# A change to a kernel

A Trainium2 kernel in raw Bass. Each change is traced through the code before it is run; then its result is given, and at the end why.

## The inputs

The reference program's inputs, by name, type and shape:

~~~text
x: float32 [32, 128, 128]
cond_1024: float32 [32, 128]
L0_cond_W_z: float32 [128, 128]
L0_cond_U_z: float32 [128, 128]
L0_cond_C_z: float32 [128, 128]
L0_cond_b_z: float32 [128]
L0_cond_W_r: float32 [128, 128]
L0_cond_U_r: float32 [128, 128]
L0_cond_C_r: float32 [128, 128]
L0_cond_b_r: float32 [128]
L0_cond_W: float32 [128, 128]
L0_cond_U: float32 [128, 128]
L0_cond_C: float32 [128, 128]
L0_cond_b: float32 [128]
L1_cond_router_w: float32 [8, 128]
L1_cond_router_t_w: float32 [8, 128]
L1_cond_router_bias: float32 [8]
L1_cond_sw1: float32 [256, 128]
L1_cond_sw3: float32 [256, 128]
L1_cond_sw2: float32 [128, 256]
L1_cond_rw1: float32 [8, 64, 128]
L1_cond_rw2: float32 [8, 128, 64]
L2_cond_base_up: float32 [128, 128]
L2_cond_base_down: float32 [128, 128]
L2_cond_ln_gamma: float32 [128]
L2_cond_ln_beta: float32 [128]
L2_cond_W1: float32 [128, 128]
L2_cond_bias1: float32 [128]
L2_cond_W2: float32 [128, 4096]
L2_cond_bias2: float32 [4096]
L3_cond_Wx: float32 [128, 128]
L3_cond_Wh: float32 [128, 128]
L3_cond_b: float32 [128]
~~~

## The kernel

This version passes the check below. Parts that the changes do not touch are left out, as marked.

~~~python
import concourse.bass as bass
from concourse import mybir
from contextlib import ExitStack
B, T, D = 32, 128, 128
NE, HR, HS = 8, 64, 256
R = 8
ST = 8
NC = T // ST
CB = ST * B
GB = 16
ROUTER_EPS = 1e-9
LN_EPS = 1e-5
EULER = 2.718281828459045
V_R, V_Z, V_H, V_T, V_B, V_END = 0, 128, 256, 384, 392, 520
G_COND = 0
G_C = 96
G_W = G_C + 392
G_U = G_W + 384
G_END = G_U + 384
M_SW1, M_SW3, M_RW1, M_SW2, M_RW2, M_RT, M_RB = 0, 256, 512, 1024, 1280, 1792, 1800
M_END = M_RB + 16
A_DOWN, A_UP, A_W1, A_GAMMA, A_BETA, A_BIAS1, A_BIAS2, A_WX, A_WH = 0, 128, 256, 384, 385, 386, 387, 419, 547
A_END = A_WH + 128
K_ID, K_HOT, K_MASK, K_LT = 0, 128, 128 + CB, 128 + CB + GB
K_END = K_LT + NE * NE
A1, B1, A2, B2 = range(4)
def recurrent_stack_kernel(nc, x_t, gru_pack, add_rows, cond_nat, moe_pack, ada_pack, w2_pack, const_pack, out_t):
    f32, bf16, f32r = mybir.dt.float32, mybir.dt.bfloat16, mybir.dt.float32r
    ALU, ACT, AX = mybir.AluOpType, mybir.ActivationFunctionType, mybir.AxisListType
    ctx = ExitStack()
    with ctx:
        def sb(name, shape, dt=f32):
            return ctx.enter_context(nc.sbuf_tensor(name, shape, dt))
        def bank(name):
            return ctx.enter_context(nc.psum_tensor(name, [128, 512], f32))
        def sem(name):
            return ctx.enter_context(nc.semaphore(name))
# ... lines 38 to 41 left out
        ada = sb("ada", [128, A_END])
# ... lines 43 to 45 left out
        hot = sb("hot", [96, CB], bf16)
        vparts = sb("vparts", [96, V_END], bf16)
        vres = sb("vres", [96, V_END])
        vtop = sb("vtop", [96, V_END], bf16)
        gate_hi, gate_lo = sb("gate_hi", [128, 3 * D], f32r), sb("gate_lo", [128, 3 * D], f32r)
        up_hi, up_lo = sb("up_hi", [128, M_SW2], f32r), sb("up_lo", [128, M_SW2], f32r)
        x_hi, x_lo = sb("x_hi", [128, CB], f32r), sb("x_lo", [128, CB], f32r)
        x0_hi, x0_lo = sb("x0_hi", [128, CB], f32r), sb("x0_lo", [128, CB], f32r)
        filler = sb("filler", [128, 256], bf16)
        adapt = sb("adapt", [128, 4, B, R])
        adapt_t = sb("adapt_t", [128, 2, 2, 128])
        u_scaled = sb("u_scaled", [128, 3 * D])
        table_load = sb("table_load", [1, 1])
# ... lines 59 to 67 left out
        x1 = sb("x1", [128, CB])
# ... lines 69 to 82 left out
        mid = sb("mid", [128, CB])
# ... lines 84 to 86 left out
        ps_a, ps_b, ps_c = bank("ps_a"), bank("ps_b"), bank("ps_c")
        s_cond_w, s_gru, s_rows, s_cond, s_moe, s_ada, s_const, s_h30 = (
            sem(n) for n in ("cond_weights_loaded", "gru_loaded", "rows_loaded", "cond_loaded", "moe_loaded",
                             "ada_loaded", "const_loaded", "rnn_start_loaded"))
# ... lines 91 to 96 left out
            "v_middle_ready", "gate_w_high", "gate_w_low", "up_w_high_half", "up_w_low_half", "filler_ready"))
        ln_dve, ln_pow, ln_tp = sem("ln_dve"), sem("ln_rsqrt_done"), sem("ln_transposed")
        c_ready, h2_mm, h2_ready = (sem(n) for n in ("ln_out_ready", "ada_hidden_mm", "ada_hidden_ready"))
        w_mm, w_out, t_mm, t_out, u_ready = (sem(n) for n in (
            "adapter_mm", "adapter_ready", "adapter_transposed", "adapter_t_ready", "u_scaled_ready"))
        LN_VAR, LN_OUT = 6, 7
        t_term_mm, t_term_ready = sem("t_term_mm"), sem("t_term_ready")
        r_mm, z_mm, c_mm = sem("reset_mm"), sem("update_mm"), sem("cand_mm")
        r_ready, z_ready, cand_ready = sem("reset_ready"), sem("update_ready"), sem("cand_ready")
        rh_ready, take_ready, h_ready = (sem(n) for n in ("reset_h_ready", "take_ready", "h_ready"))
        n_mm, n_ready = sem("rnn_mm"), sem("rnn_ready")
        x_hi_ready, x_lo_ready, x0_hi_ready, x0_lo_ready = (sem(n) for n in ("x_high", "x_low", "x0_high", "x0_low"))
        x0_ready, router_mm, neg_ready, exp_ready, sum_ready, gate_chain, gates_ready = (sem(n) for n in (
            "x0_ready", "router_mm", "neg_logits_ready", "exp_ready", "exp_plus_one_ready", "gates_chain",
            "gates_ready"))
        sw1_mm, sw3_mm, sig_ready, sa_ready, shared_ready = (sem(n) for n in (
            "sw1_mm", "sw3_mm", "sigmoid_ready", "silu_ready", "shared_hidden_ready"))
        even_ready = sem("even_gates_ready")
        wide_ready = sem("gates_wide_half")
        rw1_mm, gelu_ready, gate_tp, hid_ready = (sem(n) for n in (
            "rw1_mm_half", "gelu_half", "gates_transposed_half", "hidden_half"))
        moe_mm, x1_ready = sem("moe_out_mm"), sem("x1_ready")
        u_mm, um_ready, pre_mm, mid_ready = (sem(n) for n in (
            "u_mm", "u_masked", "mid_pre_mm", "mid_ready"))
        v_product_mm, vm_ready, ada_mm, x2_ready, y_ready = (sem(n) for n in (
            "v_mm_done", "v_masked", "adapter_out_mm", "x2_ready", "y_ready"))
# ... lines 123 to 127 left out
        def cols(s, n=1):
            return slice(s * B, (s + n) * B)
# ... lines 130 to 135 left out
        def wide(a):
            return a.unsqueeze(2).broadcast_to([128, 2, NE])
        MOE_BANKS, RNN_BANKS = (ps_a, ps_z[1]), (ps_n, ps_a)
        def has(c, lag):
            return not isinstance(c, int) or 0 <= c - lag < NC
        FIRST_LOOP, LAST_LOOP = 5, 14
        LAST = NC - 1
        HALF = (slice(0, CB // 2), slice(CB // 2, CB))
        HG = CB // 4
        ADAPTER_MM = (0, 0, 0, 0, 2, 3, 2, 2, 2, 3, 2, 4, 2, 4, 2, 4)
        EVACUATE = ((0, 4, 0), (0, 6, 0), (0, 7, 0), (1, 0, 0))
        WARM_START, WARM_SPLIT, WARM = 16, 22, ((4, 5), (0, 3), (1, 2))
        GATE_STEPS, OTHER = 17, 13
        RNN_EARLY = 3
        def RNN_STEP(c, s):
            return c * ST + (s + RNN_EARLY - 3 * ST)
        def run_iterations(iteration, eng):
            for c in range(FIRST_LOOP):
                iteration(c // 2, c % 2)
            with eng.Fori(0, (LAST_LOOP + 1 - FIRST_LOOP) // 2) as i:
                iteration(i + FIRST_LOOP // 2, 1)
                iteration(i + (FIRST_LOOP + 1) // 2, 0)
            iteration(LAST // 2, LAST % 2)
        def need(eng, semaphore, count):
            if not isinstance(count, int) or count > 0:
                eng.wait_ge(semaphore, count)
        def of_parity(h, p, lag):
            return h + (p - lag) // 2 + 1
# ... lines 164 to 175 left out
            def iteration(h, p):
                c = 2 * h + p
                if has(c, -1) and not (isinstance(c, int) and c == 0):
                    sp.wait_ge(x0_ready, c)
                    sp.dma_start(xin[1 - p][:, :], x_t[:, bass.ds(c * CB + CB, CB)]).then_inc(x_loaded[1 - p], 16)
                if has(c, 3):
                    sp.wait_ge(y_ready, c - 2)
                    sp.dma_start(out_t[:, bass.ds((c - 3) * CB, CB)], yout[1 - p][:, :]).then_inc(y_stored[1 - p], 16)
# ... lines 184 to 193 left out
        def _(pool):
            def low_x(k, p):
                pool.wait_ge(x_hi_ready, k + 1)
                pool.tensor_tensor(x_lo[:, :], xin[p][:, :], x_hi[:, :].bitcast(f32),
                                   ALU.subtract).then_inc(x_lo_ready, 1)
# ... lines 199 to 212 left out
            pool.tensor_tensor(gate_lo[:, :], gru[:, G_W:G_U], gate_hi[:, :].bitcast(f32),
                               ALU.subtract).then_inc(gate_lo_ready, 1)
            def iteration(h, p):
                c = 2 * h + p
                if has(c, 1):
                    pool.wait_ge(neg_ready, c)
                    pool.tensor_tensor(expneg[:, 0, :], euler[:, :], neglog[:, :], ALU.pow).then_inc(exp_ready, 1)
                    pool.wait_ge(exp_ready, c)
                    pool.tensor_tensor(expneg[:, 1, :], expneg[:, 0, :], ones_wide[:, :], ALU.add).then_inc(sum_ready, 1)
                if has(c, 0) and has(c, -1):
                    low_x(c + 1, 1 - p)
                if has(c, 1):
                    pool.wait_ge(gate_chain, (c - 1) * (GATE_STEPS - 1) + OTHER + 1)
                    pool.tensor_tensor(even_gates, chosen, wide(other), ALU.mult).then_inc(even_ready, 1)
                if has(c, 3):
                    pool.wait_ge(x2_ready, c - 2)
                    pool.wait_ge(n_ready, c * ST - 2 * ST)
                    need(pool, y_stored[1 - p], 16 * of_parity(h, p, 5))
# ... lines 231 to 241 left out
        def _(pe):
            mm = nc.tensor.matmul
            def keep_warm(n, bank_of_zeros=ps_n):
                for _ in range(n):
                    mm(bank_of_zeros[:, 0:256], filler[:, 0:128], filler[:, :], start=True, stop=True)
# ... lines 247 to 256 left out
            def high_product(out, w, s_hi, first):
                mm(out, w, s_hi, start=first, stop=False, skip_group_check=True)
            def high_products(out, w_hi, w_lo, s_hi, first):
                high_product(out, w_hi, s_hi, first)
                high_product(out, w_lo, s_hi, False)
            def low_product(out, w_hi, s_lo):
                return mm(out, w_hi, s_lo, start=False, stop=True, skip_group_check=True)
            def per_batch_terms(out, v, first):
                mm(out, vparts[:, v:v + 128], hot[:, :], start=first, stop=False, skip_group_check=True)
            def project_low(out, n):
                low_product(out, gate_hi[:, n * 128:(n + 1) * 128], x_lo[:, :])
            def gate_u(n):
                return u_scaled[:, n * 128:(n + 1) * 128]
            def project_r_terms(p):
                per_batch_terms(ps_rh[1 - p][:, 0:CB], V_R, True)
            def project_r(c, p):
                pe.wait_ge(x_hi_ready, c + 2)
                per_batch_terms(ps_rh[1 - p][:, CB:2 * CB], V_H, False)
                high_products(ps_rh[1 - p][:, 0:CB], gate_hi[:, 0:D], gate_lo[:, 0:D], x_hi[:, :], False)
            def project_h(p):
                w = slice(2 * D, 3 * D)
                high_products(ps_rh[1 - p][:, CB:2 * CB], gate_hi[:, w], gate_lo[:, w], x_hi[:, :], False)
            def project_rh_low(c, p):
                pe.wait_ge(x_lo_ready, c + 2)
                project_low(ps_rh[1 - p][:, 0:CB], 0)
                project_low(ps_rh[1 - p][:, CB:2 * CB], 2)
            def project_z(p):
                out, w = ps_z[1 - p][:, 0:CB], slice(D, 2 * D)
                per_batch_terms(out, V_Z, True)
                high_products(out, gate_hi[:, w], gate_lo[:, w], x_hi[:, :], False)
                project_low(out, 1)
            def adapter_mm(part_rank):
                m, r = divmod(part_rank, R)
                bank_m = (ps_a, ps_b, ps_c, ps_a)[m]
                if part_rank == 0:
                    pe.wait_ge(h2_ready, 1)
                if r == 0:
                    pe.wait_ge(s_w2[m], 16)
                if part_rank == 3 * R:
                    pe.wait_ge(w_out, 1)
                last = mm(bank_m[:, r * B:(r + 1) * B], w2[:, m, r, :], adah[:, 1, :], start=True, stop=True)
                if r == R - 1:
                    last.then_inc(w_mm, 1)
            def setup(c, s, slot):
# ... lines 301 to 309 left out
                if (c, s, slot) == (0, 7, 0):
                    pe.wait_ge(v_ready, 4)
                    pe.wait_ge(w_out, 2)
                    for k in range(2):
                        last = mm(ps_b[:, k * NE:(k + 1) * NE], hot[:, k * 128:(k + 1) * 128],
                                  vparts[:, V_T:V_T + NE], start=True, stop=True)
                    last.then_inc(t_term_mm, 1)
                if (c, s, slot) == (1, 1, 0):
                    pe.wait_ge(w_out, 4)
                    for k, m in enumerate((A1, B2)):
                        for g in range(2):
                            last = nc.tensor.transpose(ps_a[:, (2 * k + g) * 128:(2 * k + g + 1) * 128],
                                                       adapt[:, m, g * GB:(g + 1) * GB, :], ident)
                    last.then_inc(t_mm, 1)
            def group(t, g):
                return t.rearrange("p (t b) -> p t b", b=B)[:, :, g * GB:(g + 1) * GB]
            def down_product(c):
                pe.wait_ge(x1_ready, c - 1)
                mm(ps_a[:, 0:CB], ada[:, A_DOWN:A_DOWN + D], x1[:, :], start=True, stop=False, skip_group_check=True)
            def low_rank(part, src, done):
                for g in range(2):
                    last = mm(ps_a[:, CB + g * 128:CB + (g + 1) * 128], adapt[:, part, g * GB:(g + 1) * GB, :],
                              group(src[:, :], g), start=False, stop=True, skip_group_check=True)
                last.then_inc(done, 1)
            def u_product():
                low_rank(A2, x1, u_mm)
            def v_product():
                low_rank(B1, mid, v_product_mm)
            def add_low_rank(c, masked, k, done):
                pe.wait_ge(masked, c - 1)
                for g in range(2):
                    last = mm(group(ps_a[:, 0:CB], g), adapt_t[:, k, g, :], proj[:, g], start=False, stop=True,
                              skip_group_check=True)
                last.then_inc(done, 1)
            def up_product_of_mid(c):
                pe.wait_ge(mid_ready, c - 1)
                mm(ps_a[:, 0:CB], ada[:, A_UP:A_UP + D], mid[:, :], start=True, stop=False, skip_group_check=True)
            def router(c, p):
                pe.wait_ge(x0_ready, c)
                if isinstance(c, int) and c == 1:
                    pe.wait_ge(s_moe, 16)
                    pe.wait_ge(t_term_ready, 1)
                for k in range(2):
                    last = mm(ps_b[:, k * NE:(k + 1) * NE], x0[1 - p][:, k * 128:(k + 1) * 128],
                              moe[:, M_RT:M_RT + NE], start=True, stop=True)
                last.then_inc(router_mm, 1)
            def up_high(out, part, k):
                w = slice(k * 128, (k + 1) * 128)
                high_products(out[:, part * CB:(part + 1) * CB], up_hi[:, w], up_lo[:, w], x0_hi[:, :], part == 0)
            def up_low(out, part, k):
                return low_product(out[:, part * CB:(part + 1) * CB], up_hi[:, k * 128:(k + 1) * 128], x0_lo[:, :])
            def gates_by_row(half):
                out, wide = (ps_c, ps_b)[half], gates_wide[half]
                for k in range(2):
                    for tile in range(2):
                        last = nc.tensor.transpose(
                            out[:, k * CB + tile * 128:k * CB + (tile + 1) * 128],
                            wide[:, tile, 2 * k:2 * k + 2, :], ident)
                last.then_inc(gate_tp, 1)
            def moe_down(k, half, banks=(ps_a, ps_a)):
                col, src = (M_SW2 + k * 128, shared[:, k]) if k < 2 else (M_RW2 + (k - 2) * 128, hid[:, k - 2])
                part = slice(half * 128, (half + 1) * 128)
                first = k == 0 and (half == 0 or banks[0] is not banks[1])
                return mm(banks[half][:, part], moe[:, col:col + 128], src[:, part], start=first,
                          stop=(k == 5), skip_group_check=True)
            def slot_a(h, p, c, s):
# ... lines 376 to 382 left out
                if has(c, 2):
                    if s == 5:
                        need(pe, n_ready, c * ST - 2 * ST)
                        rnn_bias(slice(0, CB))
                    if s == 0:
                        moe_down(5, 1).then_inc(moe_mm, 1)
                    if s == 1:
                        u_product()
                    if s == 3:
                        v_product()
                if has(c, 1):
                    if s == 0:
                        router(c, p)
                    if s == 1:
                        pe.wait_ge(x0_lo_ready, c)
                        up_low(ps_c, 0, 0)
                    if s == 2:
                        up_low(ps_b, 0, 2)
                        up_high(ps_b, 1, 3)
                        up_low(ps_b, 1, 3).then_inc(sw3_mm, 1)
                    if s == 3:
                        pe.wait_ge(sa_ready, c)
                        high_product(ps_c[:, 0:CB], up_hi[:, 4 * D:5 * D], x0_hi[:, :], True)
                    if s == 4:
                        pe.wait_ge(shared_ready, c)
                        up_high(ps_b, 0, 6)
                        up_high(ps_b, 1, 7)
                        up_low(ps_b, 0, 6)
                    if s == 6:
# ... lines 412 to 419 left out
            def rnn_step(q, k, step, out=ps_n):
                before = rnn[q][:, cols(k - 1)] if k else rnn[1 - q][:, cols(ST - 1)]
                need(pe, n_ready, step)
                if isinstance(step, int) and step == 0:
                    pe.wait_ge(s_h30, 16)
                mm(out[:, cols(k)], ada[:, A_WH:A_WH + D], before, start=False, stop=True,
                   skip_group_check=True).then_inc(n_mm, 1)
            def rnn_bias(part, out=ps_n):
                mm(out[:, part], vparts[:, V_B:V_END], hot[:, part], start=True, stop=False,
                   skip_group_check=True)
            def rnn_input(q, part, out=ps_n):
                mm(out[:, part], ada[:, A_WX:A_WX + D], x2[q][:, part], start=False, stop=True,
                   skip_group_check=True)
            def second_recurrence(c, p, s):
                if s == ST - RNN_EARLY and has(c, 2):
                    pe.wait_ge(x2_ready, c - 1)
                    rnn_input(p, slice(0, CB))
                if has(c, 3 if s < ST - RNN_EARLY else 2):
                    k = (s + RNN_EARLY) % ST
                    q = p if s >= ST - RNN_EARLY else 1 - p
                    rnn_step(q, k, RNN_STEP(c, s))
            def slot_b(h, p, c, s):
                if isinstance(c, int):
                    setup(c, s, 1)
                if s != ST - RNN_EARLY:
                    second_recurrence(c, p, s)
                if has(c, 1):
                    if s == 0:
                        if isinstance(c, int) and c == 1:
                            pe.wait_ge(up_lo_ready, 2)
                        pe.wait_ge(x0_hi_ready, c)
                        up_high(ps_c, 0, 0)
                        up_high(ps_c, 1, 1)
                    if s == 1:
                        up_low(ps_c, 1, 1).then_inc(sw1_mm, 1)
                        pe.wait_ge(neg_ready, c)
                        up_high(ps_b, 0, 2)
                    if s == 3:
                        high_product(ps_c[:, 0:CB], up_lo[:, 4 * D:5 * D], x0_hi[:, :], False)
                        up_high(ps_c, 1, 5)
                        up_low(ps_c, 0, 4)
                        up_low(ps_c, 1, 5).then_inc(rw1_mm, 1)
                    if s == 4:
                        up_low(ps_b, 1, 7).then_inc(rw1_mm, 1)
                    if s == 5:
                        need(pe, x2_ready, c - 1)
                        moe_down(0, 0)
                        moe_down(0, 1)
                    if s == 6:
                        moe_down(1, 0)
                        moe_down(1, 1)
                        pe.wait_ge(wide_ready, 2 * c)
                        pe.wait_ge(gelu_ready, 2 * c)
                        gates_by_row(1)
                    if s == 7:
                        moe_down(3, 1)
                        pe.wait_ge(hid_ready, 2 * c)
                        moe_down(4, 0)
                        moe_down(4, 1)
                        moe_down(5, 0)
                if has(c, 2):
                    if s == 0:
                        down_product(c)
                    if s == 1:
                        if isinstance(c, int) and c == 2:
                            pe.wait_ge(t_out, 1)
                        add_low_rank(c, um_ready, 1, pre_mm)
                    if s == 2:
                        up_product_of_mid(c)
                    if s == 4:
                        add_low_rank(c, vm_ready, 0, ada_mm)
                if has(c, -1):
                    if s == 2:
                        project_r(c, p)
                    if s == 3:
                        project_h(p)
                    if s == 4:
                        project_rh_low(c, p)
                if s == ST - RNN_EARLY:
                    second_recurrence(c, p, s)
# ... lines 500 to 507 left out
            def iteration(h, p):
                c = 2 * h + p
                for s in range(ST):
# ... lines 511 to 521 left out
                    if has(c, 0):
                        pe.wait_ge(rh_ready, c * ST + s + 1)
                        mm(ps_rh[p][:, CB + s * B:CB + (s + 1) * B], gate_u(2), rh[:, :], start=False, stop=True,
                           skip_group_check=True).then_inc(c_mm, 1)
                    slot_b(h, p, c, s)
            run_iterations(iteration, pe)
            def step(chunk, k):
                out = RNN_BANKS[k * 2 // ST] if chunk == LAST else ps_n
                rnn_step(chunk % 2, k, chunk * ST + k, out)
            c = NC
            moe_down(5, 1).then_inc(moe_mm, 1)
            router(c, 0)
            step(LAST - 2, 3)
            pe.wait_ge(x0_hi_ready, c)
            up_high(ps_c, 0, 0)
            up_high(ps_c, 1, 1)
            down_product(c)
            u_product()
            pe.wait_ge(x0_lo_ready, c)
            up_low(ps_c, 0, 0)
            up_low(ps_c, 1, 1).then_inc(sw1_mm, 1)
            pe.wait_ge(neg_ready, c)
            up_high(ps_b, 0, 2)
            up_high(ps_b, 1, 3)
            up_low(ps_b, 0, 2)
            up_low(ps_b, 1, 3).then_inc(sw3_mm, 1)
            step(LAST - 2, 4)
            add_low_rank(c, um_ready, 1, pre_mm)
            step(LAST - 2, 5)
            up_product_of_mid(c)
            v_product()
            step(LAST - 2, 6)
            for half, read_out in enumerate((sa_ready, shared_ready)):
                pe.wait_ge(read_out, c)
                out, k = (ps_c, ps_b)[half], 4 + 2 * half
                up_high(out, 0, k)
                up_high(out, 1, k + 1)
                up_low(out, 0, k)
                up_low(out, 1, k + 1).then_inc(rw1_mm, 1)
                if half == 0:
                    step(LAST - 2, 7)
# ... lines 563 to 584 left out
            def low_rank_half(h, part, src, ready, done):
                pe.wait_ge(ready, h + 1)
                for g in range(2):
                    last = mm((ps_b, ps_c)[h][:, g * HG:(g + 1) * HG], adapt[:, part, g * GB:(g + 1) * GB, :],
                              group(src[:, HALF[h]], g), start=(g == 0), stop=True, skip_group_check=True)
                last.then_inc(done, 1)
            def add_half(h, base, k, masked_half, done):
                pe.wait_ge(masked_half, h + 1)
                for g in range(2):
                    last = mm(group(base[h][:, 0:CB // 2], g), adapt_t[:, k, g, :],
                              proj[:, g, h * ST // 2:(h + 1) * ST // 2], start=False, stop=True,
                              skip_group_check=True)
                last.then_inc(done, 1)
            def u_half(h):
                low_rank_half(h, A2, x1, x1_half, u_mm_half)
                mm(ps_rh[h][:, 0:CB // 2], ada[:, A_DOWN:A_DOWN + D], x1[:, HALF[h]], start=True, stop=False,
                   skip_group_check=True)
            def v_half(h):
                low_rank_half(h, B1, mid, mid_half, v_mm_half)
                mm(ps_z[h][:, 0:CB // 2], ada[:, A_UP:A_UP + D], mid[:, HALF[h]], start=True, stop=False,
                   skip_group_check=True)
# ... lines 606 to 629 left out
        def _(act):
            act.dma_start(cond[:, :], cond_nat).then_inc(s_cond, 16)
            act.dma_start(rows[:, :], add_rows).then_inc(s_rows, 16)
            act.dma_start(const[:, :], const_pack).then_inc(s_const, 16)
            fn = nc.scalar.activation
            act.wait_ge(s_fill, 1)
            fn(table_load[:, :], filler[0:1, 0:1], ACT.Gelu)
            act.wait_ge(x_loaded[0], 16)
            fn(x_hi[:, :], xin[0][:, :], ACT.Copy).then_inc(x_hi_ready, 1)
            act.wait_ge(s_const, 16)
            fn(hot[:, :], const[0:96, K_HOT:K_HOT + CB], ACT.Copy).then_inc(s_hot, 1)
            act.wait_ge(s_gru, 16)
            fn(gate_hi[:, :], gru[:, G_W:G_U], ACT.Copy).then_inc(gate_hi_ready, 1)
            act.wait_ge(v_mid_ready, 1)
            fn(vparts[32:64, 0:V_T], vtop[32:64, 0:V_T], ACT.Copy).then_inc(v_ready, 1)
            def high_x0(c, p):
                act.wait_ge(x0_ready, c)
                fn(x0_hi[:, :], x0[1 - p][:, :], ACT.Copy).then_inc(x0_hi_ready, 1)
            def gelu_mid(c):
                act.wait_ge(pre_mm, c - 1)
                fn(mid[:, :], ps_a[:, 0:CB], ACT.Gelu).then_inc(mid_ready, 1)
            def tanh_w1(c):
                act.wait_ge(sw1_mm, c)
                fn(shared[:, :, :], ps_c[:, :].rearrange("p (k n) -> p k n", k=2),
                   ACT.Tanh, scale=0.5).then_inc(sig_ready, 1)
            def gelu_hidden(c, half):
                act.wait_ge(rw1_mm, 2 * c - 1 + half)
                fn(hid[:, 2 * half:2 * half + 2, :], (ps_c, ps_b)[half][:, :].rearrange(
                    "p (k n) -> p k n", k=2), ACT.Gelu).then_inc(gelu_ready, 1)
            def slot_a(c, p, s):
                if s == 0 and has(c, 1):
                    high_x0(c, p)
                if isinstance(c, int) and (c, s) == (0, 2):
                    act.wait_ge(v_mid_ready, 2)
                    fn(vparts[32:64, V_T:], vtop[32:64, V_T:], ACT.Copy).then_inc(v_ready, 1)
                if isinstance(c, int) and c == 0 and s in (4, 5):
                    if s == 4:
                        act.wait_ge(s_moe, 16)
                    part = slice((s - 4) * 512, (s - 3) * 512)
                    fn(up_hi[:, part], moe[:, part], ACT.Copy).then_inc(up_hi_ready, 1)
                if isinstance(c, int) and (c, s) == (0, 1):
                    act.wait_ge(h2_mm, 1)
                    fn(adah[:, 1, :], ps_c[:, 0:B], ACT.Gelu, bias=ada[:, A_BIAS1:A_BIAS1 + 1]).then_inc(h2_ready, 1)
                if s == 2 and has(c, 2):
                    gelu_mid(c)
                if s == 6 and has(c, 1):
                    widen(c, 1)
            def widen(c, half):
                act.wait_ge(gates_ready, c)
                fn(gates_wide[half][:, :, :, :], gates[:, :, 4 * half:4 * half + 4].unsqueeze(3).broadcast_to(
                    [128, 2, NE // 2, HR]), ACT.Copy).then_inc(wide_ready, 1)
            def slot_b(h, c, p, s):
                if has(c, 1):
                    if s == 1:
                        tanh_w1(c)
                    if s in (3, 4):
                        gelu_hidden(c, s - 3)
                    if s == 5:
                        widen(c, 0)
                if s == 1 and has(c, 0) and has(c, -1):
                    act.wait_ge(x_loaded[1 - p], 16 * of_parity(h, p, -1))
                    fn(x_hi[:, :], xin[1 - p][:, :], ACT.Copy).then_inc(x_hi_ready, 1)
            def rnn_tanh(q, k, step, src=ps_n):
                act.wait_ge(n_mm, step + 1)
                fn(rnn[q][:, cols(k)], src[:, cols(k)], ACT.Tanh).then_inc(n_ready, 1)
            def iteration(h, p):
                c = 2 * h + p
# ... lines 697 to 717 left out
            def step(chunk, k):
                rnn_tanh(chunk % 2, k, chunk * ST + k, RNN_BANKS[k * 2 // ST] if chunk == LAST else ps_n)
            def gelu_mid_half(h):
                act.wait_ge(pre_half, h + 1)
                fn(mid[:, HALF[h]], ps_rh[h][:, 0:CB // 2], ACT.Gelu).then_inc(mid_half, 1)
            c = NC
            high_x0(c, 0)
            step(LAST - 2, 3)
            tanh_w1(c)
            step(LAST - 2, 4)
            gelu_mid(c)
            step(LAST - 2, 5)
            step(LAST - 2, 6)
            gelu_hidden(c, 0)
# ... lines 732 to 746 left out
        def _(dve):
            v = nc.vector
            links = [0]
            def link(ins):
                links[0] += 1
                ins.then_inc(setup_chain, 1)
                dve.wait_ge(setup_chain, links[0])
            dve.wait_ge(s_cond, 16)
            ln_count = [0]
            def ln(ins):
                ln_count[0] += 1
                ins.then_inc(ln_dve, 1)
                dve.wait_ge(ln_dve, ln_count[0])
# ... lines 760 to 769 left out
            def split_terms(part, steps):
                for n in steps:
                    if n == 0:
                        link(v.tensor_copy(vparts[:, part], rows[:, part]))
                    if n == 1:
                        link(v.tensor_tensor(vres[:, part], rows[:, part], vparts[:, part], ALU.subtract))
                    if n == 2:
                        v.tensor_copy(vtop[:, part], vres[:, part]).then_inc(v_mid_ready, 1)
                        dve.wait_ge(v_mid_ready, 1 if part.start == 0 else 2)
                        v.tensor_tensor(vparts[64:96, part], vres[64:96, part], vtop[64:96, part],
                                        ALU.subtract).then_inc(v_ready, 1)
# ... lines 781 to 788 left out
            def setup(c, s, slot):
                if c == 0 and s in (0, 1) and slot:
                    split_terms(slice(V_T, V_END), ((0, 1), (2,))[s])
                if c == 0 and s in (5, 6) and slot:
                    part = slice((s - 5) * 512, (s - 4) * 512)
                    dve.wait_ge(up_hi_ready, s - 4)
                    v.tensor_tensor(up_lo[:, part], moe[:, part], up_hi[:, part].bitcast(f32),
                                    ALU.subtract).then_inc(up_lo_ready, 1)
                if (c, s, slot) == (0, 7, 1):
                    dve.wait_ge(t_term_mm, 1)
                    v.tensor_copy(t_term[:, :], ps_b[:, 0:2 * NE]).then_inc(t_term_ready, 1)
                if (c, s, slot) in EVACUATE:
                    m = EVACUATE.index((c, s, slot))
                    dve.wait_ge(w_mm, m + 1)
                    out = adapt[:, m].rearrange("p b r -> p r b")
                    bias = ada[:, A_BIAS2 + m * R:A_BIAS2 + (m + 1) * R].unsqueeze(2).broadcast_to([128, R, B])
                    v.tensor_tensor(out, (ps_a, ps_b, ps_c, ps_a)[m][:, 0:CB].rearrange("p (r b) -> p r b", b=B),
                                    bias, ALU.add).then_inc(w_out, 1)
                if (c, s, slot) == (1, 1, 0):
                    dve.wait_ge(t_mm, 1)
                    v.tensor_copy(adapt_t[:, :, :, :].rearrange("p k g n -> p (k g n)"), ps_a[:, :]).then_inc(t_out, 1)
            def masked(c, done, out_sem):
                dve.wait_ge(done, c - 1)
                v.tensor_tensor(proj[:, :, :, :].rearrange("p g t b -> p (g t) b"),
                                ps_a[:, CB:2 * CB].rearrange("p (n b) -> p n b", b=GB),
                                mask.unsqueeze(1).broadcast_to([128, 2 * ST, GB]), ALU.mult).then_inc(out_sem, 1)
            def gate_steps(c, steps):
                done = (c - 1) * (GATE_STEPS - 1)
                def after(n):
                    dve.wait_ge(gate_chain, done + n + 1)
                for n in steps:
                    if n == 0:
                        dve.wait_ge(sum_ready, c)
                        ins = v.reciprocal(score, expneg[:, 1, :].rearrange("p (k e) -> p k e", k=2))
                    if n == 1:
                        after(0)
                        ins = v.tensor_tensor(biased, score, moe[:, M_RB:M_RB + 2 * NE].rearrange(
                            "p (k e) -> p k e", k=2), ALU.add)
                    if n == 2:
                        after(1)
                        ins = v.tensor_tensor(at_least, by_j, by_e, ALU.is_ge)
                    if n == 3:
                        ins = v.tensor_tensor(above, by_j, by_e, ALU.is_gt)
                    if n == 4:
                        after(2)
                        ins = v.tensor_tensor(at_least, at_least, lt.unsqueeze(1).broadcast_to([128, 2, NE, NE]),
                                              ALU.mult)
                    if n == 5:
                        after(4)
                        ins = v.tensor_tensor(beats, above, at_least, ALU.max)
                    if n == 6:
                        after(5)
                        ins = v.reduce_sum(rank, beats, axis=AX.X)
                    if n == 7:
                        after(6)
                        ins = v.tensor_scalar(chosen, rank, 2.0, None, ALU.is_lt)
                    if n == 8:
                        after(7)
                        ins = v.tensor_tensor(picked, chosen, score, ALU.mult)
                    if n == 9:
                        after(8)
                        ins = v.reduce_sum(den, picked, axis=AX.X)
                    if n == 10:
                        after(9)
                        ins = v.tensor_scalar(ok, den, ROUTER_EPS, 2.0, ALU.is_gt, ALU.mult)
                    if n == 11:
                        ins = v.tensor_scalar(den_eps, den, ROUTER_EPS, None, ALU.add)
                    if n == 12:
                        after(11)
                        ins = v.reciprocal(rden, den_eps)
                    if n == 13:
                        ins = v.tensor_scalar(other, ok, -0.5, 1.0, ALU.mult, ALU.add)
                    if n == 14:
                        after(12)
                        ins = v.tensor_tensor(scale, ok, rden, ALU.mult)
                    if n == 15:
                        after(14)
                        ins = v.tensor_tensor(scaled_gates, picked, wide(scale), ALU.mult)
                    if n == 16:
                        after(15)
                        dve.wait_ge(even_ready, c)
                        v.tensor_tensor(gates[:, :, :], scaled_gates, even_gates, ALU.add).then_inc(gates_ready, 1)
                    else:
                        ins.then_inc(gate_chain, 1)
            def flat(t):
                return t.rearrange("p k n -> p (k n)")
            def gate_half(c, half):
                dve.wait_ge(gate_tp, 2 * c - 1 + half)
                part = flat(hid[:, 2 * half:2 * half + 2, :])
                v.tensor_tensor(part, part, (ps_c, ps_b)[half][:, :], ALU.mult).then_inc(hid_ready, 1)
            def negate_logits(c):
                dve.wait_ge(router_mm, c)
                v.scalar_tensor_tensor(neglog[:, :], ps_b[:, 0:2 * NE], -1.0, t_term[:, :], ALU.mult,
                                       ALU.subtract).then_inc(neg_ready, 1)
            def low_x0(c, p):
                dve.wait_ge(x0_hi_ready, c)
                v.tensor_tensor(x0_lo[:, :], x0[1 - p][:, :], x0_hi[:, :].bitcast(f32),
                                ALU.subtract).then_inc(x0_lo_ready, 1)
            def silu_w1(c):
                dve.wait_ge(sig_ready, c)
                v.scalar_tensor_tensor(flat(shared[:, :, :]), flat(shared[:, :, :]), 1.0, ps_c[:, :],
                                       ALU.add, ALU.mult).then_inc(sa_ready, 1)
            def times_w3(c):
                dve.wait_ge(sw3_mm, c)
                dve.wait_ge(sa_ready, c)
                v.tensor_tensor(flat(shared[:, :, :]), flat(shared[:, :, :]), ps_b[:, :],
                                ALU.mult).then_inc(shared_ready, 1)
            def make_x1(part, p, src, done, count, ready):
                dve.wait_ge(done, count)
                v.scalar_tensor_tensor(x1[:, part], src[:, part], 1.0 / 6.0, x0[p][:, part], ALU.mult,
                                       ALU.add).then_inc(ready, 1)
            def make_x2(c, p):
                dve.wait_ge(ada_mm, c - 1)
                need(dve, y_ready, c - 3)
                v.scalar_tensor_tensor(x2[p][:, :], x1[:, :], 2.0, ps_a[:, 0:CB], ALU.mult,
                                       ALU.add).then_inc(x2_ready, 1)
# ... lines 905 to 926 left out
            def slot_b(c, p, s):
                if isinstance(c, int):
                    setup(c, s, 1)
                if has(c, 2):
                    if s == 3:
                        masked(c, v_product_mm, vm_ready)
                if s == 4 and has(c, 1):
                    gate_steps(c, range(9, 12))
                if s == 4 and has(c, 2):
                    make_x2(c, p)
                if s == 4 and has(c, 1):
                    gate_steps(c, range(12, 13))
                if has(c, 1):
                    if s == 0:
                        low_x0(c, p)
                    if s == 2:
                        silu_w1(c)
                        gate_steps(c, range(3, 4))
                    if s == 3:
                        gate_steps(c, range(4, 6))
                    if s == 6:
                        gate_half(c, 1)
                if s == ST - 1 and has(c, 0):
                    dve.wait_ge(h_ready, c * ST + ST)
                    v.scalar_tensor_tensor(x0[p][:, :], hist[p][:, :], 0.5, xin[p][:, :], ALU.mult,
                                           ALU.add).then_inc(x0_ready, 1)
# ... lines 953 to 971 left out
                    slot_b(c, p, s)
            run_iterations(iteration, dve)
            c = NC
            make_x1(slice(0, CB), 0, ps_a, moe_mm, c - 1, x1_ready)
            negate_logits(c)
            low_x0(c, 0)
            masked(c, u_mm, um_ready)
            silu_w1(c)
            times_w3(c)
            gate_steps(c, range(0, 4))
            masked(c, v_product_mm, vm_ready)
            gate_steps(c, range(4, 10))
            make_x2(c, 0)
# ... lines 985 to 990 left out
            for h in range(2):
                make_x1(HALF[h], 1, MOE_BANKS[h], moe_half, h + 1, x1_half)
            def masked_half(h, done, ready):
                dve.wait_ge(done, h + 1)
                v.tensor_tensor(proj[:, :, h * ST // 2:(h + 1) * ST // 2, :],
                                (ps_b, ps_c)[h][:, 0:2 * HG].rearrange("p (g t b) -> p g t b", g=2, b=GB),
                                mask.unsqueeze(1).unsqueeze(1).broadcast_to([128, 2, ST // 2, GB]),
                                ALU.mult).then_inc(ready, 1)
# ... lines 999 to 1012 left out
_INPUTS = ["x_t", "gru_pack", "add_rows", "cond_nat", "moe_pack", "ada_pack", "w2_pack", "const_pack"]
def kernel(**inputs):
# ... lines 1015 to 1028 left out
    moe_pack = np.concatenate(
        [n(1, "sw1").T, n(1, "sw3").T, n(1, "rw1").reshape(NE * HR, D).T,
         n(1, "sw2").T.reshape(2, 128, D).transpose(1, 0, 2).reshape(128, 2 * D),
         n(1, "rw2").transpose(0, 2, 1).reshape(NE // 2, 2 * HR, D).transpose(1, 0, 2).reshape(128, NE // 2 * D),
         n(1, "router_w").T, np.broadcast_to(np.tile(n(1, "router_bias"), 2), (128, 2 * NE))], axis=1)
# ... lines 1034 to 1039 left out
    for part in range(3):
        hot[part * B:(part + 1) * B] = np.tile(np.eye(B, dtype=f32), (1, ST))
# ... lines 1042 to 1048 left out
    for name in _INPUTS:
        v = np.ascontiguousarray(values[name])
        arrays[name + "_dram"] = v
        args.append(nc.dram_tensor(name + "_dram", v.shape, mb.dt.from_np(v.dtype), kind="ExternalInput").ap())
    args.append(nc.dram_tensor("out_dram", (D, T * B), mb.dt.float32, kind="ExternalOutput").ap())
# ... lines 1054 to 1057 left out
~~~

## The check

Each version is built for the chip and then run in the instruction-level simulator with its race detector on. The run must end, and the outputs must be finite and agree with the reference within bounds. A version can fail by a data race, a semaphore race, a deadlock, NaN or inf, wrong values, a read of memory that it has not written, or a refusal by the build. The simulator fills memory that was never written with NaN and refuses most reads of bytes that still belong to an earlier tile.

## Change 1, to the kernel above

~~~diff
--- before.py
+++ after.py
@@ -49,6 +49,9 @@
         vtop = sb("vtop", [96, V_END], bf16)
         gate_hi, gate_lo = sb("gate_hi", [128, 3 * D], f32r), sb("gate_lo", [128, 3 * D], f32r)
         up_hi, up_lo = sb("up_hi", [128, M_SW2], f32r), sb("up_lo", [128, M_SW2], f32r)
+        base_hi, base_lo = sb("base_hi", [128, 2 * D], f32r), sb("base_lo", [128, 2 * D], f32r)
+        x1_hi, x1_lo = sb("x1_hi", [128, CB], f32r), sb("x1_lo", [128, CB], f32r)
+        mid_hi, mid_lo = sb("mid_hi", [128, CB], f32r), sb("mid_lo", [128, CB], f32r)
         x_hi, x_lo = sb("x_hi", [128, CB], f32r), sb("x_lo", [128, CB], f32r)
         x0_hi, x0_lo = sb("x0_hi", [128, CB], f32r), sb("x0_lo", [128, CB], f32r)
         filler = sb("filler", [128, 256], bf16)
@@ -100,12 +103,15 @@
         w_mm, w_out, t_mm, t_out, u_ready = (sem(n) for n in (
             "adapter_mm", "adapter_ready", "adapter_transposed", "adapter_t_ready", "u_scaled_ready"))
         LN_VAR, LN_OUT = 6, 7
+        base_hi_ready, base_lo_ready = sem("base_w_high"), sem("base_w_low")
         t_term_mm, t_term_ready = sem("t_term_mm"), sem("t_term_ready")
         r_mm, z_mm, c_mm = sem("reset_mm"), sem("update_mm"), sem("cand_mm")
         r_ready, z_ready, cand_ready = sem("reset_ready"), sem("update_ready"), sem("cand_ready")
         rh_ready, take_ready, h_ready = (sem(n) for n in ("reset_h_ready", "take_ready", "h_ready"))
         n_mm, n_ready = sem("rnn_mm"), sem("rnn_ready")
         x_hi_ready, x_lo_ready, x0_hi_ready, x0_lo_ready = (sem(n) for n in ("x_high", "x_low", "x0_high", "x0_low"))
+        x1_hi_ready, x1_lo_ready, mid_hi_ready, mid_lo_ready = (sem(n) for n in (
+            "x1_high", "x1_low", "mid_high", "mid_low"))
         x0_ready, router_mm, neg_ready, exp_ready, sum_ready, gate_chain, gates_ready = (sem(n) for n in (
             "x0_ready", "router_mm", "neg_logits_ready", "exp_ready", "exp_plus_one_ready", "gates_chain",
             "gates_ready"))
@@ -221,6 +227,10 @@
                     pool.tensor_tensor(expneg[:, 1, :], expneg[:, 0, :], ones_wide[:, :], ALU.add).then_inc(sum_ready, 1)
                 if has(c, 0) and has(c, -1):
                     low_x(c + 1, 1 - p)
+                if has(c, 2) and not (isinstance(c, int) and c == LAST + 2):
+                    pool.wait_ge(mid_hi_ready, c - 1)
+                    pool.tensor_tensor(mid_lo[:, :], mid[:, :], mid_hi[:, :].bitcast(f32),
+                                       ALU.subtract).then_inc(mid_lo_ready, 1)
                 if has(c, 1):
                     pool.wait_ge(gate_chain, (c - 1) * (GATE_STEPS - 1) + OTHER + 1)
                     pool.tensor_tensor(even_gates, chosen, wide(other), ALU.mult).then_inc(even_ready, 1)
@@ -323,18 +333,24 @@
                     last.then_inc(t_mm, 1)
             def group(t, g):
                 return t.rearrange("p (t b) -> p t b", b=B)[:, :, g * GB:(g + 1) * GB]
-            def down_product(c):
-                pe.wait_ge(x1_ready, c - 1)
-                mm(ps_a[:, 0:CB], ada[:, A_DOWN:A_DOWN + D], x1[:, :], start=True, stop=False, skip_group_check=True)
-            def low_rank(part, src, done):
+            def down_high(c):
+                if isinstance(c, int) and c == 2:
+                    pe.wait_ge(base_lo_ready, 1)
+                pe.wait_ge(x1_hi_ready, c - 1)
+                high_products(ps_a[:, 0:CB], base_hi[:, 0:D], base_lo[:, 0:D], x1_hi[:, :], True)
+            def down_low(c):
+                pe.wait_ge(x1_lo_ready, c - 1)
+                low_product(ps_a[:, 0:CB], base_hi[:, 0:D], x1_lo[:, :])
+            def low_rank(part, src, first):
                 for g in range(2):
                     last = mm(ps_a[:, CB + g * 128:CB + (g + 1) * 128], adapt[:, part, g * GB:(g + 1) * GB, :],
-                              group(src[:, :], g), start=False, stop=True, skip_group_check=True)
-                last.then_inc(done, 1)
+                              group(src[:, :], g), start=(first and g == 0), stop=True, skip_group_check=True)
+                return last
             def u_product():
-                low_rank(A2, x1, u_mm)
-            def v_product():
-                low_rank(B1, mid, v_product_mm)
+                low_rank(A2, x1, False).then_inc(u_mm, 1)
+            def v_product(c):
+                pe.wait_ge(mid_ready, c - 1)
+                low_rank(B1, mid, True)
             def add_low_rank(c, masked, k, done):
                 pe.wait_ge(masked, c - 1)
                 for g in range(2):
@@ -342,8 +358,11 @@
                               skip_group_check=True)
                 last.then_inc(done, 1)
             def up_product_of_mid(c):
-                pe.wait_ge(mid_ready, c - 1)
-                mm(ps_a[:, 0:CB], ada[:, A_UP:A_UP + D], mid[:, :], start=True, stop=False, skip_group_check=True)
+                w = slice(D, 2 * D)
+                pe.wait_ge(mid_hi_ready, c - 1)
+                high_products(ps_a[:, 0:CB], base_hi[:, w], base_lo[:, w], mid_hi[:, :], False)
+                pe.wait_ge(mid_lo_ready, c - 1)
+                low_product(ps_a[:, 0:CB], base_hi[:, w], mid_lo[:, :]).then_inc(v_product_mm, 1)
             def router(c, p):
                 pe.wait_ge(x0_ready, c)
                 if isinstance(c, int) and c == 1:
@@ -387,22 +406,20 @@
                     if s == 0:
                         moe_down(5, 1).then_inc(moe_mm, 1)
                     if s == 1:
+                        down_low(c)
                         u_product()
                     if s == 3:
-                        v_product()
+                        up_product_of_mid(c)
                 if has(c, 1):
                     if s == 0:
                         router(c, p)
-                    if s == 1:
-                        pe.wait_ge(x0_lo_ready, c)
-                        up_low(ps_c, 0, 0)
                     if s == 2:
                         up_low(ps_b, 0, 2)
                         up_high(ps_b, 1, 3)
                         up_low(ps_b, 1, 3).then_inc(sw3_mm, 1)
                     if s == 3:
                         pe.wait_ge(sa_ready, c)
-                        high_product(ps_c[:, 0:CB], up_hi[:, 4 * D:5 * D], x0_hi[:, :], True)
+                        up_high(ps_c, 0, 4)
                     if s == 4:
                         pe.wait_ge(shared_ready, c)
                         up_high(ps_b, 0, 6)
@@ -450,12 +467,13 @@
                         pe.wait_ge(x0_hi_ready, c)
                         up_high(ps_c, 0, 0)
                         up_high(ps_c, 1, 1)
-                    if s == 1:
-                        up_low(ps_c, 1, 1).then_inc(sw1_mm, 1)
                         pe.wait_ge(neg_ready, c)
                         up_high(ps_b, 0, 2)
+                    if s == 1:
+                        pe.wait_ge(x0_lo_ready, c)
+                        up_low(ps_c, 0, 0)
+                        up_low(ps_c, 1, 1).then_inc(sw1_mm, 1)
                     if s == 3:
-                        high_product(ps_c[:, 0:CB], up_lo[:, 4 * D:5 * D], x0_hi[:, :], False)
                         up_high(ps_c, 1, 5)
                         up_low(ps_c, 0, 4)
                         up_low(ps_c, 1, 5).then_inc(rw1_mm, 1)
@@ -479,13 +497,13 @@
                         moe_down(5, 0)
                 if has(c, 2):
                     if s == 0:
-                        down_product(c)
+                        down_high(c)
                     if s == 1:
                         if isinstance(c, int) and c == 2:
                             pe.wait_ge(t_out, 1)
                         add_low_rank(c, um_ready, 1, pre_mm)
                     if s == 2:
-                        up_product_of_mid(c)
+                        v_product(c)
                     if s == 4:
                         add_low_rank(c, vm_ready, 0, ada_mm)
                 if has(c, -1):
@@ -535,7 +553,8 @@
             pe.wait_ge(x0_hi_ready, c)
             up_high(ps_c, 0, 0)
             up_high(ps_c, 1, 1)
-            down_product(c)
+            down_high(c)
+            down_low(c)
             u_product()
             pe.wait_ge(x0_lo_ready, c)
             up_low(ps_c, 0, 0)
@@ -548,9 +567,9 @@
             step(LAST - 2, 4)
             add_low_rank(c, um_ready, 1, pre_mm)
             step(LAST - 2, 5)
+            v_product(c)
+            step(LAST - 2, 6)
             up_product_of_mid(c)
-            v_product()
-            step(LAST - 2, 6)
             for half, read_out in enumerate((sa_ready, shared_ready)):
                 pe.wait_ge(read_out, c)
                 out, k = (ps_c, ps_b)[half], 4 + 2 * half
@@ -645,9 +664,14 @@
             def high_x0(c, p):
                 act.wait_ge(x0_ready, c)
                 fn(x0_hi[:, :], x0[1 - p][:, :], ACT.Copy).then_inc(x0_hi_ready, 1)
+            def high_x1(c):
+                act.wait_ge(x1_ready, c - 1)
+                fn(x1_hi[:, :], x1[:, :], ACT.Copy).then_inc(x1_hi_ready, 1)
             def gelu_mid(c):
                 act.wait_ge(pre_mm, c - 1)
                 fn(mid[:, :], ps_a[:, 0:CB], ACT.Gelu).then_inc(mid_ready, 1)
+                act.wait_ge(mid_ready, c - 1)
+                fn(mid_hi[:, :], mid[:, :], ACT.Copy).then_inc(mid_hi_ready, 1)
             def tanh_w1(c):
                 act.wait_ge(sw1_mm, c)
                 fn(shared[:, :, :], ps_c[:, :].rearrange("p (k n) -> p k n", k=2),
@@ -679,6 +703,11 @@
                 fn(gates_wide[half][:, :, :, :], gates[:, :, 4 * half:4 * half + 4].unsqueeze(3).broadcast_to(
                     [128, 2, NE // 2, HR]), ACT.Copy).then_inc(wide_ready, 1)
             def slot_b(h, c, p, s):
+                if isinstance(c, int) and (c, s) == (1, 0):
+                    act.wait_ge(s_ada, 16)
+                    fn(base_hi[:, :], ada[:, A_DOWN:A_DOWN + 2 * D], ACT.Copy).then_inc(base_hi_ready, 1)
+                if s == 0 and has(c, 2):
+                    high_x1(c)
                 if has(c, 1):
                     if s == 1:
                         tanh_w1(c)
@@ -722,6 +751,7 @@
                 fn(mid[:, HALF[h]], ps_rh[h][:, 0:CB // 2], ACT.Gelu).then_inc(mid_half, 1)
             c = NC
             high_x0(c, 0)
+            high_x1(c)
             step(LAST - 2, 3)
             tanh_w1(c)
             step(LAST - 2, 4)
@@ -804,6 +834,10 @@
                     bias = ada[:, A_BIAS2 + m * R:A_BIAS2 + (m + 1) * R].unsqueeze(2).broadcast_to([128, R, B])
                     v.tensor_tensor(out, (ps_a, ps_b, ps_c, ps_a)[m][:, 0:CB].rearrange("p (r b) -> p r b", b=B),
                                     bias, ALU.add).then_inc(w_out, 1)
+                if (c, s, slot) == (1, 5, 1):
+                    dve.wait_ge(base_hi_ready, 1)
+                    v.tensor_tensor(base_lo[:, :], ada[:, A_DOWN:A_DOWN + 2 * D], base_hi[:, :].bitcast(f32),
+                                    ALU.subtract).then_inc(base_lo_ready, 1)
                 if (c, s, slot) == (1, 1, 0):
                     dve.wait_ge(t_mm, 1)
                     v.tensor_copy(adapt_t[:, :, :, :].rearrange("p k g n -> p (k g n)"), ps_a[:, :]).then_inc(t_out, 1)
@@ -884,6 +918,10 @@
                 dve.wait_ge(x0_hi_ready, c)
                 v.tensor_tensor(x0_lo[:, :], x0[1 - p][:, :], x0_hi[:, :].bitcast(f32),
                                 ALU.subtract).then_inc(x0_lo_ready, 1)
+            def low_x1(c):
+                dve.wait_ge(x1_hi_ready, c - 1)
+                v.tensor_tensor(x1_lo[:, :], x1[:, :], x1_hi[:, :].bitcast(f32),
+                                ALU.subtract).then_inc(x1_lo_ready, 1)
             def silu_w1(c):
                 dve.wait_ge(sig_ready, c)
                 v.scalar_tensor_tensor(flat(shared[:, :, :]), flat(shared[:, :, :]), 1.0, ps_c[:, :],
@@ -939,6 +977,9 @@
                 if has(c, 1):
                     if s == 0:
                         low_x0(c, p)
+                if s == 0 and has(c, 2):
+                    low_x1(c)
+                if has(c, 1):
                     if s == 2:
                         silu_w1(c)
                         gate_steps(c, range(3, 4))
@@ -975,6 +1016,7 @@
             make_x1(slice(0, CB), 0, ps_a, moe_mm, c - 1, x1_ready)
             negate_logits(c)
             low_x0(c, 0)
+            low_x1(c)
             masked(c, u_mm, um_ready)
             silu_w1(c)
             times_w3(c)
~~~

### Trace

1. The diff in order.
- Eight f32r buffers: `base_hi/lo` [128,256], `x1_hi/lo`, `mid_hi/lo` [128,256].
- Six semaphores: `base_*`, `x1_*`, `mid_*`.
- Pool: `mid_lo` in `iteration`, skipped at c = 17.
- PE: `down_product` becomes `down_high` and `down_low`. `low_rank` takes `first`. `v_product` starts the bank. `up_product_of_mid` becomes a three-product split with `first=False` and carries `v_product_mm`.
- PE slots: `up_low(ps_c, 0, 0)` moves to slot_b s1, `up_high(ps_b, 0, 2)` to slot_b s0, and the `up_lo` × `x0_hi` product of weight tile 4 to slot_a s3. The tail is reordered likewise.
- ACT: `high_x1`, the `mid_hi` copy, `base_hi`.
- DVE: `base_lo` at (1,5,1), `low_x1` at slot_b s0, and the tail.

2. Legality and space. Each buffer is 256 × 4 = 1 KiB per partition, 8 KiB in all. The full total cannot be formed from the printed lines, and the printed buffers are small. `mid_lo` on Pool has SBUF operands only, all starting at partition 0. Matmul outputs stay in ps_a, within 512 fp32 columns. The matmul pairs are f32r with f32r (base, x1_hi and so on) or f32 with f32 (adapt, mid).

3. `base_hi/lo`, first write before first read? ACT at (1,0) waits `s_ada` and copies `ada[:, 0:256]`, which is A_DOWN 0..127 and A_UP 128..255. DVE waits `base_hi_ready` ≥ 1, so the ada load is ordered before its read too. PE at c == 2 waits `base_lo_ready` ≥ 1, which implies the high half. Later trips follow on the same PE queue. `base_hi[:, D:2D]` is the up part, as A_UP requires. Covered.

4. Does ps_a accumulate correctly?
- c = 2: `down_high` has start=True on 0:256. The Trainium skill's PSUM page says such a matmul clears the bits of the whole 2 KiB bank, so columns 256:512 are clear as well.
- `base_lo` × `x1_hi` and `down_low` then add on 0:256. `u_product` with `first` False overwrites 256:512. `add_low_rank` adds on 0:256.
- `v_product` g=0 has start=True on 256:384 and clears every bit of the bank. g=1 on 384:512 finds clear bits and overwrites.
- `up_product_of_mid` has `first=False`: its first product finds bits clear on 0:256 and overwrites the old pre-activation, and the next two products add. The second `add_low_rank` adds on top.
The values are the intended sums.

5. Is data cleared or overwritten while still needed? `v_product` waits `mid_ready` ≥ c-1, so gelu has finished reading 0:256. Columns 256:512 were read by the first `masked`, since `add_low_rank` waited `um_ready`. Every PE write of this round precedes `v_product_mm`, because the increment sits on the last low product and matmuls complete in order. DVE's `masked` thus reads ps_a with PE idle on that bank. PE's next ps_a write waits `vm_ready`. After `ada_mm`, `moe_down(0, 0)` still waits `x2_ready`. No bank conflict.

6. Is `u_mm` sound? `u_product` follows `down_low`, and `u_mm` is on its last matmul; between it and `um_ready` the printed slots put nothing in ps_a. `down_high` waits `x1_hi_ready`, which implies `x1_ready`, so `make_x1` has finished reading the MoE sums before the start=True write. The removed wait on `x1_ready` is replaced.

7. Reuse of x1, x1_hi and x1_lo. The next `make_x1` waits `moe_mm`, which follows `down_high`, `down_low` and `u_product` on PE. `down_low` waited `x1_lo_ready`, which implies that DVE's read of x1_hi and ACT's read of x1 ended. The next ACT write of x1_hi waits the new `x1_ready`, hence all of these. `low_x1` reads x1 that DVE itself wrote. The skill's Vector page warns that issue order does not make that safe, but the chain `x1_ready` → ACT → `x1_hi_ready` supplies the wait.

8. Reuse of mid, mid_hi and mid_lo. ACT's copy of its own `mid` waits `mid_ready` ≥ c-1. The next gelu waits `pre_mm`. PE reaches that only after `up_product_of_mid`, which waited both `mid_hi_ready` and `mid_lo_ready`, so ACT's copy and Pool's read are over and `v_product` has read mid. Pool's next write of mid_lo waits the next `mid_hi_ready`, later still. Ordered. At c = 17 the half functions read `mid` directly, after the same PE work.

9. Counts. x1_hi and x1_lo: c = 2..15 give 14, and the tail c = 16 gives 15; PE waits c-1, so 1 at c = 2, 8 at c = 9, 15 at 16. mid_hi matches through `gelu_mid`. mid_lo needs 15 as well, so Pool must run `iteration` at c = 16. Lines 231 to 241 hold Pool's tail and are left out. The guard against c == LAST + 2 = 17 shows that calls reach past 15, and the tail's `gate_steps` already needs `sum_ready` = 16 from that function. At c = 17 `has(17, 2)` is true and no mid_hi comes, so the guard is needed and present.

10. Can Pool stall a cycle? At trip c it first does exp and sum (need `neg_ready`), then `low_x` (ACT slot_b s1), then waits `mid_hi_ready`. That needs ACT slot_a s2, then `pre_mm` at PE slot_b s1, then `um_ready`, `x1_lo` and `x0_lo`. None of these needs Pool's later `even_gates` or y. Pool's previous y block waits `n_ready` ≥ (c-1)·8-16, reached at step index (c-1)·8-17, which is s = 4 of trip c-1. PE slot_a s3 then gets mid_lo.

11. Can `low_x1` at DVE slot_b s0 stall? It waits ACT's `high_x1`, which waits `make_x1`. The loop's call of `make_x1` is in lines left out (905 to 926). The tail's order, `make_x1`, `negate_logits`, `low_x0`, then `masked(u_mm)`, places it ahead of `low_x0` and so ahead of slot_b s0. `moe_mm` comes at PE slot_a s0. If the loop mirrors the tail, no cycle.

12. Moved ps_b and ps_c work. `up_high(ps_b, 0, 2)` still follows the wait on `neg_ready` ≥ c, so the logits are read before the bank restarts. `up_low(ps_c, 0, 0)` still follows the `x0_lo_ready` wait and `up_high(ps_c, 0, 0)`, and precedes the `sw1_mm` increment. `up_high(ps_c, 0, 4)` starts the bank after `sa_ready`, so silu has read it; tile 5 then overwrites clear columns.

13. Tail, c = 16. PE: `down_high`, `down_low`, `u_product`, up lows, step 4, add, step 5, `v_product`, step 6, `up_product_of_mid`. ACT: `high_x0`, `high_x1`, step 3, tanh, step 4, gelu with copy, step 5. DVE: `low_x1` before `masked(u_mm)`. PE's step 6 needs `n_ready` of step 5, after gelu on ACT, whose `pre_mm` is already issued. It drains.

14. Weighing. No fault is established. The riskiest new access is `up_product_of_mid` with `first=False` on columns whose old data remain; the start=True in `v_product`, `start=(first and g == 0)`, closes it by clearing the bank's bits. The residual doubt is in the omitted DVE slot_a and Pool tail. The forecast is a pass.

Verdict before the run: it passes the check (chance of passing: 87 in 100).

### Result

The version passed the check.

## Why change 1 passed

A near version deadlocked:

~~~text
DeadlockException: Deadlock detected!
simulate(): machine quiescent with 6 timeline(s) still parked — deadlock:
  The program has branches, so an instruction said to be still to come may never run.
  Core 0: PL is stuck at I-303 (TensorTensor, kernel.py:232): mid_high (Sem160) is 15 and must be >= 16. Everything found on this core that adds to it has run; ACT I-2587 (Activation, kernel.py:674) is the last in program order.
  Core 0: ACT is stuck at I-3818 (EventSemaphore, just after kernel.py:723): barrier_Pool_Activation_PE_DVE_SP_release (Sem97) is 0 and must be >= 1. PL I-3827 (EventSemaphore) would add 4, but comes 8 instructions after I-303, where PL is stuck.
[cut]
~~~

From that version to this one:

~~~diff
--- before.py
+++ after.py
@@ -228,5 +228,5 @@
                 if has(c, 0) and has(c, -1):
                     low_x(c + 1, 1 - p)
-                if has(c, 2):
+                if has(c, 2) and not (isinstance(c, int) and c == LAST + 2):
                     pool.wait_ge(mid_hi_ready, c - 1)
                     pool.tensor_tensor(mid_lo[:, :], mid[:, :], mid_hi[:, :].bitcast(f32),
~~~

The likeliest place for this change to break is the added Pool subtraction past the steady loop.

`NC = T // ST` is 16 and `LAST` is 15. `gelu_mid` increments `mid_hi_ready` once per call, for c = 2 to 16, which is 15 increments. In the last chunk `gelu_mid_half` writes `mid` by halves and increments only `mid_half`. At c = 17 `has(c, 2)` still holds, because 17 - 2 = 15 is below 16, so without a guard Pool would run `pool.wait_ge(mid_hi_ready, c - 1)` with 16.

The near version did that. Its message says `mid_high (Sem160) is 15 and must be >= 16` with PL stuck at I-303, and that everything adding to it has run. ACT then waits at the barrier whose release comes from PL I-3827, behind I-303. The only differing line is the guard `not (isinstance(c, int) and c == LAST + 2)`, which drops this one trip. Nothing needs that `mid_lo`, since `v_half` multiplies by `mid` itself.

The deciding rule comes from the code and the message: a wait must not exceed the increments that its producer makes.

The PSUM reuse holds by the skill's zero-region rule: `start=(first and g == 0)` in `low_rank`, which `v_product` calls with `first` True, clears the bits of all of `ps_a`, so `up_product_of_mid` overwrites first and then adds.

The trace in hindsight. The forecast was right. Step 9 decided it: it counted 15 increments and found that c = 17 has no matching one, as the near run shows. Step 4 closed the PSUM risk.

Step 1 is false: "Eight f32r buffers"; the diff adds six (`base_hi`, `base_lo`, `x1_hi`, `x1_lo`, `mid_hi`, `mid_lo`). Step 2 is false: "8 KiB in all"; six buffers of 1 KiB make 6 KiB per partition.

Step 9 inferred Pool's tail and step 11 the place of `make_x1` in DVE's `slot_a`, both of them in left-out lines. The pass settles, for the simulator, that Pool reaches c = 16 and that `low_x1` does not stall. A chip was not run.

To carry over. When a per-chunk stage with a counted wait is added to a pipeline whose last chunk runs through different functions, count the producer's increments through the tail and compare them with the highest count that the new wait asks for.
